# Feed-forward phases: beta staged once per phase in the attention maxima rows for the residual add, plus reordered Vector and Scalar work around masking, folding and the prologue

A Trainium2 kernel in raw Bass, reviewed for correctness before it was run.

## The reference

~~~python
import numpy as np
import jax
import jax.numpy as jnp
def _softmax(x, axis=-1):
    return jax.nn.softmax(x, axis=axis)
def _gelu(x):
    return jax.nn.gelu(x, approximate=True)
def _silu(x):
    return jax.nn.silu(x)
def _sigmoid(x):
    return jax.nn.sigmoid(x)
def _layernorm(x, axis=-1, eps=1e-05):
    m = jnp.mean(x, axis=axis, keepdims=True)
    v = jnp.var(x, axis=axis, keepdims=True)
    return (x - m) / jnp.sqrt(v + eps)
def _scatter_add(tgt, idx, src, axis=0):
    return tgt.at[idx].add(src)
def _segment_sum(src, seg, n):
    return jax.ops.segment_sum(src, seg, n)
kernel_name = 'mk_macaron_d1_jaxref_r4_f77b80'
def setup_inputs(seed: int=0):
    np.random.seed(seed)
    _w = jnp.asarray
    def _L0_attn_setup():
        import jax, jax.numpy as jnp
        import numpy as np
        B, S, D = (4, 512, 256)
        KD, VD = (256, 256)
        key = jax.random.key(seed)
        ks = jax.random.split(key, 9)
        sc_in = 1.0 / np.sqrt(D)
        sc_v = 1.0 / np.sqrt(VD)
        return {'x': jax.random.normal(ks[0], (B, S, D), dtype=jnp.float32), 'Wq': jax.random.normal(ks[1], (KD, D), dtype=jnp.float32) * sc_in, 'bq': jax.random.normal(ks[2], (KD,), dtype=jnp.float32) * 0.01, 'Wk': jax.random.normal(ks[3], (KD, D), dtype=jnp.float32) * sc_in, 'bk': jax.random.normal(ks[4], (KD,), dtype=jnp.float32) * 0.01, 'Wv': jax.random.normal(ks[5], (VD, D), dtype=jnp.float32) * sc_in, 'bv': jax.random.normal(ks[6], (VD,), dtype=jnp.float32) * 0.01, 'Wo': jax.random.normal(ks[7], (D, VD), dtype=jnp.float32) * sc_v, 'bo': jax.random.normal(ks[8], (D,), dtype=jnp.float32) * 0.01}
    _L0_attn_in = _L0_attn_setup()
    def _L0_ffn_setup():
        import jax, jax.numpy as jnp
        import numpy as np
        B, S, D = (4, 512, 256)
        P = 9
        DM = D // 4
        EPS = 1e-05
        def _mix(x, mix_kernel):
            xp = jnp.pad(x, ((0, 0), (1, 1), (0, 0)))
            return mix_kernel[0] * xp[:, :-2] + mix_kernel[1] * xp[:, 1:-1] + mix_kernel[2] * xp[:, 2:]
        def _layernorm(h, gamma, beta):
            mu = jnp.mean(h, axis=-1, keepdims=True)
            var = jnp.var(h, axis=-1, keepdims=True)
            return (h - mu) * jax.lax.rsqrt(var + EPS) * gamma + beta
        key = jax.random.key(seed)
        ks = jax.random.split(key, 12)
        sc_in = 1.0 / np.sqrt(D)
        sc_mid = 1.0 / np.sqrt(DM)
        return {'x': jax.random.normal(ks[0], (B, S, D), dtype=jnp.float32), 'mix_kernel': jax.random.normal(ks[1], (3, D), dtype=jnp.float32) * 0.5, 'W1': jax.random.normal(ks[2], (P, D, DM), dtype=jnp.float32) * sc_in, 'b1': jnp.zeros((P, DM), dtype=jnp.float32), 'W2': jax.random.normal(ks[3], (P, DM, D), dtype=jnp.float32) * sc_mid, 'b2': jnp.zeros((P, D), dtype=jnp.float32), 'Wo1': jax.random.normal(ks[4], (D, DM), dtype=jnp.float32) * sc_in, 'bo1': jnp.zeros((DM,), dtype=jnp.float32), 'Wo2': jax.random.normal(ks[5], (DM, P), dtype=jnp.float32) * sc_mid, 'bo2': jnp.zeros((P,), dtype=jnp.float32), 'gamma': jnp.ones((D,), dtype=jnp.float32), 'beta': jnp.zeros((D,), dtype=jnp.float32)}
    _L0_ffn_in = _L0_ffn_setup()
    _d = {'L0_attn_x': _L0_attn_in['x'], 'L0_attn_Wq': _L0_attn_in['Wq'], 'L0_attn_bq': _L0_attn_in['bq'], 'L0_attn_Wk': _L0_attn_in['Wk'], 'L0_attn_bk': _L0_attn_in['bk'], 'L0_attn_Wv': _L0_attn_in['Wv'], 'L0_attn_bv': _L0_attn_in['bv'], 'L0_attn_Wo': _L0_attn_in['Wo'], 'L0_attn_bo': _L0_attn_in['bo'], 'L0_ffn_mix_kernel': _L0_ffn_in['mix_kernel'], 'L0_ffn_W1': _L0_ffn_in['W1'], 'L0_ffn_b1': _L0_ffn_in['b1'], 'L0_ffn_W2': _L0_ffn_in['W2'], 'L0_ffn_b2': _L0_ffn_in['b2'], 'L0_ffn_Wo1': _L0_ffn_in['Wo1'], 'L0_ffn_bo1': _L0_ffn_in['bo1'], 'L0_ffn_Wo2': _L0_ffn_in['Wo2'], 'L0_ffn_bo2': _L0_ffn_in['bo2'], 'L0_ffn_gamma': _L0_ffn_in['gamma'], 'L0_ffn_beta': _L0_ffn_in['beta']}
    _x0 = _d['L0_attn_x']
    _d['L0_attn_x'] = jax.random.normal(jax.random.fold_in(jax.random.key(seed), 1), (2, 4096, 256), dtype=_x0.dtype)
    del _x0
    return _d
def reference(L0_attn_x, L0_attn_Wq, L0_attn_bq, L0_attn_Wk, L0_attn_bk, L0_attn_Wv, L0_attn_bv, L0_attn_Wo, L0_attn_bo, L0_ffn_mix_kernel, L0_ffn_W1, L0_ffn_b1, L0_ffn_W2, L0_ffn_b2, L0_ffn_Wo1, L0_ffn_bo1, L0_ffn_Wo2, L0_ffn_bo2, L0_ffn_gamma, L0_ffn_beta):
    def _L0_attn_ref(x, Wq, bq, Wk, bk, Wv, bv, Wo, bo):
        import jax, jax.numpy as jnp
        import numpy as np
        B, S, D = (4, 512, 256)
        KD, VD = (256, 256)
        q = jnp.einsum('bsd,kd->bsk', x, Wq) + bq
        k = jnp.einsum('bsd,kd->bsk', x, Wk) + bk
        v = jnp.einsum('bsd,vd->bsv', x, Wv) + bv
        scores = jnp.einsum('bqk,bsk->bqs', q, k) / jnp.sqrt(jnp.float32(KD))
        sign_mask = jnp.sign(scores)
        sign_mask = sign_mask + (sign_mask == 0).astype(jnp.float32)
        seq = scores.shape[-1]
        causal = jnp.tril(jnp.ones((seq, seq), dtype=bool))
        masked = jnp.where(causal, scores * sign_mask, -jnp.inf)
        weights = jax.nn.softmax(masked, axis=2)
        out = jnp.einsum('bqs,bsv->bqv', weights, v)
        return jnp.einsum('bqv,dv->bqd', out, Wo) + bo
    def _L0_ffn_ref(x, mix_kernel, W1, b1, W2, b2, Wo1, bo1, Wo2, bo2, gamma, beta):
        import jax, jax.numpy as jnp
        import numpy as np
        B, S, D = (4, 512, 256)
        P = 9
        DM = D // 4
        EPS = 1e-05
        def _mix(x, mix_kernel):
            xp = jnp.pad(x, ((0, 0), (1, 1), (0, 0)))
            return mix_kernel[0] * xp[:, :-2] + mix_kernel[1] * xp[:, 1:-1] + mix_kernel[2] * xp[:, 2:]
        def _layernorm(h, gamma, beta):
            mu = jnp.mean(h, axis=-1, keepdims=True)
            var = jnp.var(h, axis=-1, keepdims=True)
            return (h - mu) * jax.lax.rsqrt(var + EPS) * gamma + beta
        x_mixed = _mix(x, mix_kernel)
        h = jnp.einsum('bsd,pdm->bspm', x_mixed, W1) + b1
        stacked_paths = jnp.einsum('bspm,pmd->bspd', h, W2) + b2
        scores = jnp.tanh(x_mixed @ Wo1 + bo1) @ Wo2 + bo2
        idx = jnp.argmax(scores, axis=-1)
        weights = jax.nn.one_hot(idx, P, dtype=stacked_paths.dtype)
        collapsed = jnp.einsum('bspd,bsp->bsd', stacked_paths, weights)
        return _layernorm(x + collapsed, gamma, beta)
    x = L0_attn_x
    x = x + 0.5 * _L0_ffn_ref(_layernorm(x, axis=-1), L0_ffn_mix_kernel, L0_ffn_W1, L0_ffn_b1, L0_ffn_W2, L0_ffn_b2, L0_ffn_Wo1, L0_ffn_bo1, L0_ffn_Wo2, L0_ffn_bo2, L0_ffn_gamma, L0_ffn_beta)
    x = x + _L0_attn_ref(_layernorm(x, axis=-1), L0_attn_Wq, L0_attn_bq, L0_attn_Wk, L0_attn_bk, L0_attn_Wv, L0_attn_bv, L0_attn_Wo, L0_attn_bo)
    x = x + 0.5 * _L0_ffn_ref(_layernorm(x, axis=-1), L0_ffn_mix_kernel, L0_ffn_W1, L0_ffn_b1, L0_ffn_W2, L0_ffn_b2, L0_ffn_Wo1, L0_ffn_bo1, L0_ffn_Wo2, L0_ffn_bo2, L0_ffn_gamma, L0_ffn_beta)
    return x
_drawn_inputs = setup_inputs
def setup_inputs(seed=0):
    import zlib
    import numpy as np
    out = dict(_drawn_inputs(seed))
    spreads = {'L0_ffn_b1': (0.0, 0.1),
     'L0_ffn_b2': (0.0, 0.1),
     'L0_ffn_bo1': (0.0, 0.1),
     'L0_ffn_bo2': (0.0, 0.1),
     'L0_ffn_gamma': (1.0, 0.2),
     'L0_ffn_beta': (0.0, 0.1)}
    factors = {'L0_attn_bq': 47.499, 'L0_attn_bk': 30.766, 'L0_attn_bv': 2.688, 'L0_attn_bo': 3.399}
    for name, (base, spread) in spreads.items():
        noise = np.random.default_rng([zlib.crc32(name.encode()), seed]).standard_normal(out[name].shape)
        drawn = base * np.exp(spread * noise) if base else spread * noise
        out[name] = jnp.asarray(drawn.astype(out[name].dtype))
    for name, factor in factors.items():
        out[name] = (out[name] * factor).astype(out[name].dtype)
    return out
~~~

## The kernel before

This version passed the check below.

Parts that the change does not touch are left out, as marked.

~~~python
import concourse.bass as bass
from concourse import mybir
from contextlib import ExitStack
F32 = mybir.dt.float32
F16 = mybir.dt.float16
BF16 = mybir.dt.bfloat16
ALU = mybir.AluOpType
ACT = mybir.ActivationFunctionType
AX = mybir.AxisListType
P = 128
B, S, D = 2, 4096, 256
NP, DM = 9, 64
DC = D // P
TT = 512
SUB = TT // P
NTT = B * S // TT
NT = S // TT
HC = (DM + NP * DM) // P
EPS = 1e-5
XS = 64.0
WS = 64.0
QS = 32.0
BETA = 1.0 / 16
US = 2.0 ** -19
P_LOG = 8.317766166719343
MASKED = -1e30
SETS = 7
EARLY = 5
RING = 10
STATS, ROWS, MIX, ROUTE, HIDDEN = 6, 5, 3, 2, 1
FIRST = ROUTE + 1
GROUPS = ((0, 2), (2, 2), (4, 1))
GROUP_OF = (0, 0, 1, 1, 2)
LAST = HC - 1
XBUF = 3
MASKS = 3
MASK_LOADS = 3
def macaron(nc, x, Wq, bq, Wk, bk, Wv, bv, Wo, bo, mix, W1, b1, W2, b2, Wo1, bo1, Wo2, bo2,
            gamma, beta, out):
    x1 = nc.dram_tensor("x1_scratch", (B, S, D), F32, kind="Internal").ap()
    x2 = nc.dram_tensor("x2_scratch", (B, S, D), F32, kind="Internal").ap()
    oh_d = nc.dram_tensor("oh_scratch", (2, 2 * NP, TT), F16, kind="Internal").ap()
# ... lines 43 to 46 left out
    with ctx:
        def sb(name, shape, dt=F32):
            return ctx.enter_context(nc.sbuf_tensor(name, shape, dt))
        def sem(name):
            return ctx.enter_context(nc.semaphore(name))
# ... lines 52 to 66 left out
        NTC = S + 2
# ... lines 68 to 77 left out
        X_AT = RING * SUB * TT - NT * SUB * D
        assert f1.at <= X_AT
        X = R1[:, X_AT:]
        N = R3[:, :]
# ... lines 82 to 89 left out
        hlo = f2.take(2 * HC * TT, F16)
        a1, a2, a3 = Region(R1), Region(R2), Region(R3)
        ring = a1.take(RING * SUB * TT)
        KT_hi = a2.take(DC * S, F16)
        KT_lo = a2.take(DC * S, F16)
        KV_hi = a2.take(S // P * D, F16)
        KV_lo = a2.take(S // P * D, F16)
        q_hi = a3.take(2 * DC * TT, F16)
        q_lo = a3.take(2 * DC * TT, F16)
        pf = a3.take(2 * TT)
        p_hi = a3.take(SUB * TT, F16)
        p_lo = a3.take(SUB * TT, F16)
        U_hi = a3.take(DC * TT, F16)
        U_lo = a3.take(DC * TT, F16)
        xr = a3.take(SUB * D)
        rows_in = [cols(X, i * SUB * D, SUB * D) for i in range(EARLY)]
        rows_in += [a3.take(SUB * D)] * (NT - EARLY)
        xr_beside = rows_in[NT - 1]
        run_max = sb("run_max", [P, TT])
        max_row = sb("max_row", [P, TT])
        max_col = sb("max_col", [P, SUB])
        rden = sb("rden", [P, SUB])
        w1_hi = sb("w1_hi", [P, DC, HC * P], F16)
        w1_lo = sb("w1_lo", [P, DC, HC * P], F16)
        w2_hi = sb("w2_hi", [P, HC, D], F16)
        w2_lo = sb("w2_lo", [P, HC, D], F16)
        w2_twice = sb("w2_twice", [P, D], F16)
        wqk_hi = sb("wqk_hi", [P, DC, D], F16)
        wqk_lo = sb("wqk_lo", [P, DC, D], F16)
        wvo_hi = sb("wvo_hi", [P, DC, D + 8], F16)
        wvo_lo = sb("wvo_lo", [P, DC, D + 8], F16)
        wo2 = sb("wo2", [DM + 1, NP])
        b1c = sb("b1c", [P, HC])
        bo1c = sb("bo1c", [DM, 1])
        kmix = sb("kmix", [P, DC, 3])
        gamma_b = sb("gamma_b", [P, D])
        beta_b = sb("beta_b", [P, D])
        bo_b = sb("bo_b", [P, D])
        ident = sb("ident", [P, P])
# ... lines 129 to 154 left out
        PS = ctx.enter_context(nc.psum_tensor("PS", [P, 8, TT], F32))
        H_BANKS = 3
# ... lines 157 to 162 left out
        attention_weights_in = sem("attention_weights_in")
        pool_const, fold_step, folded, woT_psum = sem("pool_const"), sem("fold_step"), sem("folded"), sem("woT_psum")
        fold_sums_done, wqk_hi_done, fold_done = sem("fold_sums_done"), sem("wqk_hi_done"), sem("fold_done")
        woT_done, wqk_psum, wvo_psum = sem("woT_done"), sem("wqk_psum"), sem("wvo_psum")
        x_in = [sem(f"x_in{i}") for i in range(NT)]
        kmix_ready, w1_step, w2_step = sem("kmix_ready"), sem("w1_step"), sem("w2_step")
        w1_ready, w2_ready = sem("w1_ready"), sem("w2_ready")
        n_stat, n_var, n_eps, n_rstd, n_neg, n_shift, n_done = (
            sem("n_" + s) for s in ("stat", "var", "eps", "rstd", "neg", "shift", "done"))
        a_stat, a_var, a_eps, a_rstd, a_neg, a_part, a_shift, a_done = (
            sem("a_" + s) for s in ("stat", "var", "eps", "rstd", "neg", "part", "shift", "done"))
        nT_psum, nT_done, edges_set = sem("nT_psum"), sem("nT_done"), sem("edges_set")
        xa_done, mix_part, mix_done = sem("xa_done"), sem("mix_part"), sem("mix_done")
        xhi_done, xlo_done = sem("xhi_done"), sem("xlo_done")
        h0_psum, h_psum, hb_done, tanh_done = sem("h0_psum"), sem("h_psum"), sem("hb_done"), sem("tanh_done")
        route_psum, route_step, oh_done = sem("route_psum"), sem("route_step"), sem("oh_done")
        ohT_psum, ohT_done, oh_stored, mask_in = sem("ohT_psum"), sem("ohT_done"), sem("oh_stored"), [sem(f"mask_in{i}") for i in range(MASKS)]
        hm_done, hhi_done, hlo_done = sem("hm_done"), sem("hhi_done"), sem("hlo_done")
        third_cleared = sem("third_cleared")
        pair_done, w2_paired = sem("pair_done"), sem("w2_paired")
        o_psum, y_done, sq_done, r_eps, r_rstd = (sem("o_psum"), sem("y_done"), sem("sq_done"), sem("r_eps"),
                                                  sem("r_rstd"))
        scaled_done, xb_done, x1_done, stored = sem("scaled_done"), sem("xb_done"), sem("x1_done"), sem("stored")
        last_psum, last_y, last_sq, last_eps = sem("last_psum"), sem("last_y"), sem("last_sq"), sem("last_eps")
        last_rstd, last_scaled, last_added = sem("last_rstd"), sem("last_scaled"), sem("last_added")
        last_stored = [sem(f"last_stored{u}") for u in range(SUB)]
        a_hi, a_lo, aT_psum, aT_hi, aT_lo = sem("a_hi"), sem("a_lo"), sem("aT_psum"), sem("aT_hi"), sem("aT_lo")
        q_psum, q_hi_done, spare_free = sem("q_psum"), sem("q_hi_done"), [sem("spare_free0"), sem("spare_free1")]
        s_psum, abs_done, tri_done, max_done = sem("s_psum"), sem("abs_done"), sem("tri_done"), sem("max_done")
        maxT_psum, maxrow_psum = sem("maxT_psum"), sem("maxrow_psum")
        sub_done, exp_done, phi_done, plo_done = sem("sub_done"), sem("exp_done"), sem("phi_done"), sem("plo_done")
        u_hi_done, wvo_step = sem("u_hi_done"), sem("wvo_step")
        pv_done, u_done, out_psum, rden_done = sem("pv_done"), sem("u_done"), sem("out_psum"), sem("rden_done")
        a_in = sem("a_in")
        f_in = [sem(f"f_in{i}") for i in range(EARLY)]
        f_stat, f_var, f_eps, f_rstd, f_neg, f_shift, f_scaled = (
            sem("f_" + s) for s in ("stat", "var", "eps", "rstd", "neg", "shift", "scaled"))
# ... lines 200 to 204 left out
        POOL_CONSTS = NP + 6
# ... lines 206 to 208 left out
        BLOCKS = SUB * NT * (NT + 1) // 2
# ... lines 210 to 221 left out
        SPARE = 2 * NT
        def has_next(j, n):
            return not isinstance(j, int) or j + n < NT
        KEYS = 3
# ... lines 226 to 229 left out
        SPARE_BANK = 6
# ... lines 231 to 237 left out
        def is_int(j, value):
            return isinstance(j, int) and j == value
        def rows4(a):
            return a.rearrange("p (u d) -> p u d", u=SUB)
        def dram_tile(a, i):
# ... lines 243 to 247 left out
        AHEAD_KEYS = 3
        LATE_BANK = 4
        last_banks = PS[:, 4:6, :]
        AHEAD_ROWS = 2
        ROW_BANKS = (6, 7, 0, 1)
# ... lines 253 to 275 left out
        def mix_on(ph, t):
            return on(t) and not (ph == 1 and t == 0)
        def x_rows(t):
            return cols(X, t % NT * SUB * D, SUB * D)
        def n_rows(t):
# ... lines 281 to 302 left out
        FIRST_SET = 2
        assert FIRST_SET + EARLY == SETS
        FOLD = NTT - ROWS
# ... lines 306 to 323 left out
        def _(sp):
# ... lines 325 to 358 left out
            def ffn(ph, src, dst):
                def load_rows(t):
                    sp.dma_start(rows4(x_rows(t)), dram_tile(src, t)).then_inc(x_in[t % NT], 16)
                def spread(t):
                    g = use(ph, t)
# ... lines 364 to 371 left out
                    if g % MASKS == MASKS - 1:
                        sp.wait_ge(third_cleared, ph + 1)
                    sp.wait_ge(oh_stored, 16 * (g + 1))
                    sp.dma_start(m[DM:P, :, :], there[0:NP:2, :].unsqueeze(0).to_broadcast([DM, HC, TT]))\
# ... lines 376 to 379 left out
                def store(t):
                    g = use(ph, t)
                    sp.wait_ge(x1_done, 16 * (g + 1))
                    if g >= 1:
                        sp.wait_ge(stored, 16 * g)
                    sp.dma_start(dram_tile(dst, t), rows4(n_rows(t))).then_inc(stored, 16)
                def store_by_rows(t):
                    for u in range(SUB):
# ... lines 388 to 394 left out
                for t in turns():
                    if on(t + ROUTE):
                        spread(t + ROUTE)
                    if ph == 1 and t == -ROUTE:
                        last = B * NT - 1
                        sp.wait_ge(x2_sums, SUB * last + SUB)
                        sp.dma_start(dram_tile(x2_t, last), rows4(xr)).then_inc(x2_stored, 16)
                    if ph == 0 and t == 1:
                        load_attention_weights()
# ... lines 404 to 414 left out
            def load_first(src, i, tiles):
                for t in tiles:
                    sp.dma_start(rows4(rows_in[t]), dram_tile(src, i + t)).then_inc(f_in[t], 16)
            def attention(b):
                def load_keys(t):
                    sp.dma_start(rows4(rows_in[t]), dram_tile(x1_t, b * NT + t)).then_inc(a_in, 16)
                def load_residual(j, rows=xr):
                    s = b * NT + j
                    if rows is xr:
                        sp.wait_ge(x2_stored, 16 * (s - 1 if is_int(j, NT - 1) else s) + 1)
                    sp.dma_start(rows4(rows), dram_tile(x1_t, s)).then_inc(xr_in, 16)
                def store(j, rows=xr):
                    s = b * NT + j
                    sp.wait_ge(x2_sums, SUB * s + SUB)
                    sp.dma_start(dram_tile(x2_t, s), rows4(rows)).then_inc(x2_stored, 16)
                sp.wait_ge(stored, 16 * NTT)
                sp.wait_ge(x2_stored, 16 * (b * NT) + 1)
# ... lines 432 to 457 left out
                if b == B - 1:
                    sp.wait_ge(pv_done, blocks(sp, b, NT - 1, 2) + SUB)
                    for t in range(EARLY, NT):
                        sp.dma_start(rows4(x_rows(t)), dram_tile(x2_t, t)).then_inc(x_in[t % NT], 16)
                else:
                    store(NT - 1)
# ... lines 464 to 472 left out
        def _(pool):
            g = nc.gpsimd
            g.memset(th[DM:DM + 1, :], 1.0).then_inc(pool_const, 1)
            pool.wait_ge(pool_const, 1)
            g.memset(ident[:, :], 0.0).then_inc(pool_const, 1)
            g.memset(tri[:, :], 0.0).then_inc(pool_const, 1)
            g.memset(half[:, :], -0.5).then_inc(pool_const, 1)
            for e in range(NP):
                g.memset(prio[:, :, e:e + 1], float(NP - e)).then_inc(pool_const, 1)
            pool.wait_ge(pool_const, NP + 4)
            g.affine_select(out=ident[:, :], in_=ident[:, :], compare_op=ALU.not_equal, fill=1.0,
                            base=0, pattern=[[-1, P]], channel_multiplier=1).then_inc(pool_const, 1)
            g.affine_select(out=tri[:, :], in_=tri[:, :], compare_op=ALU.is_ge, fill=MASKED,
                            base=0, pattern=[[1, P]], channel_multiplier=-1).then_inc(pool_const, 1)
            def inverse_root(var_ready, eps_done, rstd_done, i, value, scale=1.0):
                wait_apart(pool, var_ready, value)
                g.tensor_scalar(veps[:, i, :], mv[:, i, :, 1], scale ** -2, EPS * scale ** -2, ALU.mult, ALU.add)\
                    .then_inc(eps_done, 1)
                pool.wait_ge(eps_done, value)
                g.tensor_tensor(rstd[:, i, :], veps[:, i, :], half[:, :], ALU.pow).then_inc(rstd_done, 1)
            def norm_scale(value, i, sems, scale=1.0):
                var_ready, eps_done, rstd_done, neg_done, shift_done = sems
                inverse_root(var_ready, eps_done, rstd_done, i, value, scale)
                g.tensor_scalar(neg[:, i, :], mv[:, i, :, 0], -1.0, None, ALU.mult).then_inc(neg_done, 1)
                wait_apart(pool, neg_done, value)
                pool.wait_ge(rstd_done, value)
                g.tensor_tensor(shift[:, i, :], neg[:, i, :], rstd[:, i, :], ALU.mult).then_inc(shift_done, 1)
            def ffn(ph):
                def result_scale(t):
                    k = use(ph, t)
                    pool.wait_ge(sq_done, k + 1)
                    g.tensor_scalar(y_var[:, :], y_sq[:, :], 1.0 / D, EPS, ALU.mult, ALU.add).then_inc(r_eps, 1)
                    pool.wait_ge(r_eps, k + 1)
                    if k >= 1:
                        pool.wait_ge(scaled_done, k)
                    g.tensor_tensor(y_rstd[:, :], y_var[:, :], half[:, :], ALU.pow).then_inc(r_rstd, 1)
                def residual(t):
                    k = use(ph, t)
                    if ph == 0 and t == 0:
                        pool.wait_ge(w2_ready, 1)
                    pool.wait_ge(n_done, k + 1)
                    if k >= 1:
                        pool.wait_ge(xb_done, 16 * k)
                    g.dma_start(rows4(x_rows(t)), beta_b[:, :].unsqueeze(1).to_broadcast([P, SUB, D]),
                                accum_op=ALU.add).then_inc(xb_done, 16)
                def mixed_low(t):
                    at = use(ph, t) % XBUF * DC * TT
                    pool.wait_ge(xhi_done, use(ph, t) + 1)
                    g.tensor_tensor(cols(xlo, at, DC * TT), xm, cols(xhi, at, DC * TT), ALU.subtract)\
                        .then_inc(xlo_done, 1)
                def residual_added(t):
                    k = use(ph, t)
                    pool.wait_ge(scaled_done, k + 1)
                    pool.wait_ge(xb_done, 16 * (k + 1))
                    if k >= 1:
                        pool.wait_ge(x1_done, 16 * k)
                    g.dma_start(n_rows(t), x_rows(t), accum_op=ALU.add).then_inc(x1_done, 16)
                def row_scale(u):
                    pool.wait_ge(last_sq, u + 1)
                    g.tensor_scalar(last_var_s[:, u:u + 1], y_sq[:, u:u + 1], 1.0 / D, EPS, ALU.mult, ALU.add)\
                        .then_inc(last_eps, 1)
                    pool.wait_ge(last_eps, u + 1)
                    g.tensor_tensor(last_rstd_s[:, u:u + 1], last_var_s[:, u:u + 1], half[:, u:u + 1], ALU.pow)\
                        .then_inc(last_rstd, 1)
                def turn(t):
# ... lines 538 to 553 left out
                    if on(t + STATS) and not early(ph, t + STATS):
                        k = use(ph, t + STATS)
                        if k >= 2:
                            pool.wait_ge(n_done, k - 1)
                        norm_scale(counted(ph, t + STATS) + 1, rows_set(ph, t + STATS),
                                   (n_var, n_eps, n_rstd, n_neg, n_shift))
# ... lines 560 to 565 left out
            def attention(b):
                def key_scale(t, i):
                    if t > EARLY:
                        pool.wait_ge(a_done, b * (NT - EARLY) + t - EARLY)
                    value = b * (NT - EARLY) + t - EARLY + 1
                    norm_scale(value, i, (a_var, a_eps, a_rstd, a_neg, a_part), scale=XS)
                    wait_apart(pool, a_part, value)
                    g.tensor_scalar(shift[:, i, :], shift[:, i, :], XS * BETA, None, ALU.add).then_inc(a_shift, 1)
                def key_low(t):
                    pool.wait_ge(a_hi, b * NT + t + 1)
                    g.tensor_tensor(cols(KV_lo, t * SUB * D, SUB * D), rows_in[t], cols(KV_hi, t * SUB * D, SUB * D),
                                    ALU.subtract).then_inc(a_lo, 1)
                for t in range(1, EARLY):
                    pool.wait_ge(max_done, blocks(pool, b, 2 if t < EARLY - 1 else 3, 0))
                    key_low(t)
                for t in range(EARLY, NT):
                    key_scale(t, FIRST_SET)
                    key_low(t)
                pool.wait_ge(a_done, (b + 1) * (NT - EARLY))
                first_scales(b + 1, range(EARLY))
            def first_scales(n, tiles):
                for t in tiles:
                    value, i = n * EARLY + t + 1, FIRST_SET + t
                    norm_scale(value, i, (f_var, f_eps, f_rstd, f_neg, f_shift))
                    g.tensor_scalar(key_rstd[:, t, :], rstd[:, i, :], XS, None, ALU.mult)
                    wait_apart(pool, f_shift, value)
                    g.tensor_scalar(key_shift[:, t, :], shift[:, i, :], XS, XS * BETA, ALU.mult, ALU.add)\
                        .then_inc(f_scaled, 1)
# ... lines 594 to 598 left out
        def _(dve):
# ... lines 600 to 630 left out
            def w2_lows():
                dve.wait_ge(w2_step, 4)
                v.scalar_tensor_tensor(out=w2l, in0=w2_s, scalar=WS, in1=w2h, op0=ALU.mult, op1=ALU.subtract)\
                    .then_inc(w2_ready, 1)
            def fold_offsets():
                dve.wait_ge(attention_weights_in, 16 * ATTENTION_LOADS)
# ... lines 637 to 642 left out
                v.scalar_tensor_tensor(out=off_s[:, 0:3 * DC], in0=off_s[:, 0:3 * DC], scalar=-1.0 / D,
                                       in1=bqkv_s[:, 0:3 * DC], op0=ALU.mult, op1=ALU.add).then_inc(fold_step, 1)
            def fold_products():
                dve.wait_ge(wqk_hi_done, 1)
# ... lines 647 to 710 left out
            def clear_third():
                v.memset(mask_chunk(MASKS - 1, 0)[0:DM, :], 0.0).then_inc(third_cleared, 1)
            def result_scaled(ph, t):
                dve.wait_ge(r_rstd, use(ph, t) + 1)
# ... lines 715 to 723 left out
            def output(s, u, rows=xr):
# ... lines 725 to 730 left out
                v.scalar_tensor_tensor(out=cols(rows, u * D, D), in0=banks[:, u % 2, 0:D],
                                       scalar=rden[:, u:u + 1], in1=cols(rows, u * D, D),
                                       op0=ALU.mult, op1=ALU.add).then_inc(x2_done, 1)
            def output_sums(s, u, rows):
                dve.wait_ge(x2_done, SUB * s + u + 1)
                v.bn_stats(sums_at(s, u), cols(rows, u * D, D)).then_inc(x2_sums, 1)
            def ffn(ph):
# ... lines 738 to 774 left out
                def row_added(t, u):
# ... lines 776 to 779 left out
                    dve.wait_ge(last_scaled, u + 1)
                    v.tensor_tensor(at, at, cols(x_rows(t), u * D, D), ALU.add).then_inc(last_added, 1)
                def last_turns(t):
                    result(t - 1)
# ... lines 784 to 787 left out
                    row_result(t, 2)
                    dve.wait_ge(xb_done, 16 * (use(ph, t) + 1))
                    row_added(t, 0)
                    row_added(t, 1)
# ... lines 792 to 799 left out
                def route(t, step):
# ... lines 801 to 814 left out
                    if step == 4:
                        dve.wait_ge(route_step, k + 4)
                        v.tensor_tensor(oh[:, :, :, :], r_pr[:, :, :].unsqueeze(2).to_broadcast([P, SUB, 2, NP]),
                                        r_top[:, :].unsqueeze(2).unsqueeze(3).to_broadcast([P, SUB, 2, NP]),
                                        ALU.is_equal).then_inc(oh_done, 1)
                def masked(t, c):
                    g = use(ph, t)
                    at = masked_chunk(t, c)
# ... lines 823 to 832 left out
                    else:
                        dve.wait_ge(h_psum, (HC - 1) * g + c)
                        v.scalar_tensor_tensor(out=at, in0=ps_h[:, h_bank[g, c], :], scalar=b1c[:, c:c + 1],
                                               in1=mask_chunk(g, c), op0=ALU.add, op1=ALU.mult).then_inc(hm_done, 1)
                def masked_low(t, i):
                    c, n = GROUPS[i]
# ... lines 839 to 845 left out
                def turn(t):
# ... lines 847 to 852 left out
                    if ph == 1 and scaled_late(ph, t - 2):
                        result_scaled(ph, t - 2)
                    if choice:
                        route(t + ROUTE, 0)
                    if mix:
                        mixed_before(ph, t + MIX, 0)
                    if choice:
                        route(t + ROUTE, 1)
                    if mix:
                        mixed_before(ph, t + MIX, 1)
                    if choice:
                        route(t + ROUTE, 2)
                    if mix:
                        mixed_behind(ph, t + MIX, 0)
                    if choice:
                        route(t + ROUTE, 3)
                    if mix:
                        mixed_behind(ph, t + MIX, 1)
                    if choice:
                        route(t + ROUTE, 4)
                    if here:
                        masked(t + HIDDEN, 0)
                    if ph == 0 and t == FOLD + 3:
                        fold_products()
                    if here:
                        masked(t + HIDDEN, 1)
                    if ph == 0 and t >= 2 and (t - 2) % NT < EARLY:
                        added_sums(t - 2)
                    if here:
                        masked(t + HIDDEN, 2)
                        masked(t + HIDDEN, 3)
                    if here:
                        masked_low(t + HIDDEN, 0)
                        masked(t + HIDDEN, 4)
                    if last and not left_over(ph, t - 1) and not scaled_late(ph, t - 1):
                        result_scaled(ph, t - 1)
                    if here:
                        masked_low(t + HIDDEN, 1)
                        if by_rows(ph, t + HIDDEN):
                            masked_low(t + HIDDEN, 2)
                    for k in first_of(ph, t):
                        first_moments(0, k)
                    if last and ph == 0 and scaled_late(ph, t - 1):
                        result_scaled(ph, t - 1)
                    if rows:
                        if ph == 0:
                            for u in range(SUB):
                                input_sum(t + STATS, u)
                        input_moments(t + STATS)
# ... lines 902 to 916 left out
                if ph == 0:
# ... lines 918 to 930 left out
                    w2_lows()
                    dve.wait_ge(w2_ready, 1)
                    clear_third()
                    sums(4)
# ... lines 935 to 971 left out
            def attention(b):
# ... lines 973 to 1009 left out
                def score_max(j, m, i, diagonal, before, ring_m):
# ... lines 1011 to 1018 left out
                    if isinstance(m, int) and m == 0 and i == 0:
                        v.tensor_copy(run_max[:, :], cols(ring, at, TT)).then_inc(max_done, 1)
                    else:
                        dve.wait_ge(max_done, n)
                        v.tensor_tensor(run_max[:, lo:], run_max[:, lo:], cols(ring, at, TT - lo), ALU.max)\
                            .then_inc(max_done, 1)
                def shifted(i, diagonal, ring_n):
                    lo = i * P if diagonal else 0
                    at = ring_n + i * TT + lo
                    v.tensor_tensor(cols(ring, at, TT - lo), cols(ring, at, TT - lo), max_row[:, lo:], ALU.subtract)\
                        .then_inc(sub_done, 1)
                def p_low(i, diagonal, before):
                    lo = i * P if diagonal else 0
# ... lines 1032 to 1092 left out
                def step(j):
# ... lines 1094 to 1096 left out
                    dve.wait_ge(maxT_psum, s + 1)
                    v.tensor_reduce(max_col[:, :], rows4(ps_x[:, 0, :]), AX.X, ALU.max).then_inc(spare_free[0], 1)
                    def first(i):
                        if has_o(j) and i == 1:
# ... lines 1101 to 1155 left out
                    elif has_o(j):
                        group(one_by_one(nxt, j, False) if more else [], (j, j - 1, False), last_pair)
                    if is_int(j, 0):
                        group(beginning(True), (j, j, True), diagonal, shifted_ahead=True)
                    else:
                        group(one_by_one(nxt, nxt, True) if more else [], (j, j, True), diagonal)
                if b == 0:
                    key_lows(0)
                    key_lows(1)
                    result_scaled(0, NTT - 2)
                    for c in range(DC):
                        q_low(0, c)
                    key_lows(2)
                    key_rows(3)
                    for c in range(DC):
                        q_low(1, c)
                    key_rows(4)
                    result_scaled(0, NTT - 1)
                    group(one_by_one(0, 0, True), None, lambda i: None)
                    key_lows(3)
                    rows_low(0)
                    key_lows(4)
                else:
                    maxima = superblock(0, 0, True)
                    weighted_low(-1)
                    for i in range(2):
                        score_max(*maxima[i])
                    output(s_last, 0)
                    output(s_last, 1)
                    score_max(*maxima[2])
                    score_max(*maxima[3])
                    key_rows(AHEAD_KEYS + 1)
                    output(s_last, 2)
                    output(s_last, 3)
                    rows_low(0)
                    for c in range(DC):
                        keyT_low(AHEAD_KEYS, c, LATE_BANK)
# ... lines 1193 to 1202 left out
        def _(act):
            a = nc.scalar
            act.sem_inc(abs_done, SUB)
            nT_v = nT.rearrange("p (c s) -> p c s", c=DC)
            def normalised(ph, t):
                g, i = use(ph, t), rows_set(ph, t)
                if early(ph, t):
# ... lines 1210 to 1261 left out
            def ffn(ph):
                def scores(t):
                    g = use(ph, t)
                    h = ps_h[:, h_bank[g, 0], :]
# ... lines 1266 to 1280 left out
                def pair_weights():
                    act.wait_ge(w2_ready, 1)
                    a.activation(w2_twice[0:DM, :], w2_hi[DM:P, 0, :], ACT.Copy)
                    a.activation(w2_twice[DM:P, :], w2_hi[DM:P, 0, :], ACT.Copy)
# ... lines 1285 to 1304 left out
                                           bias=off_s[:, i:i + 1])
                    ins.then_inc(folded, 1)
                def fold_woT():
                    act.wait_ge(woT_psum, 1)
                    a.activation(wo_t, PS[:, 6, :], ACT.Copy).then_inc(woT_done, 1)
                def fold_wqk_high():
                    act.wait_ge(wqk_psum, 1)
                    a.activation(wqk_hi[:, :, :].rearrange("p c d -> p (c d)"), PS[:, 7, :], ACT.Copy, scale=WS)\
                        .then_inc(wqk_hi_done, 1)
                def fold(t):
                    if t == FOLD - 1:
                        fold_sums(range(2))
                    if t == FOLD:
                        fold_sums(range(2, 3 * DC))
                    if t == FOLD + 2:
                        fold_wqk_high()
                def turn(t):
                    here, choice, mix, last = on(t + HIDDEN), on(t + ROUTE), mix_on(ph, t + MIX), on(t - 1)
                    if choice:
                        scores(t + ROUTE)
                    if mix:
                        middle(ph, t + MIX)
                    if ph == 0 and t == NTT - 1:
                        first_key_rows(0)
                        first_key_rows(1)
                    if last and by_rows(ph, t - 1):
                        row_squares(t - 1)
                    elif last and not (ph == 0 and t == NTT):
                        squares(ph, t - 1)
                    if rows_on(ph, t + ROWS):
                        normalised(ph, t + ROWS)
                    if ph == 0 and t == FOLD + 2:
                        fold_centred()
                        fold_woT()
                    if mix:
                        x_high(ph, t + MIX)
                    if choice:
                        one_hot(t + ROUTE)
                    if here:
                        masked_high(t + HIDDEN, 0)
                        masked_high(t + HIDDEN, 1)
# ... lines 1346 to 1350 left out
                if ph == 0:
                    normalised(ph, 0)
                    normalised(ph, 1)
                    transposed(ph, 0)
                    act.wait_ge(kmix_ready, 1)
                    middle(ph, 0)
                    transposed(ph, 1)
                    x_high(ph, 0)
                    normalised(ph, 2)
                    middle(ph, 1)
                    act.wait_ge(w1_ready, 1)
                    scores(0)
                    transposed(ph, 2)
                    normalised(ph, 3)
                else:
                    middle(ph, 1)
                    scores(0)
                    normalised(ph, 2)
                    one_hot(0)
                    transposed(ph, 2)
                    normalised(ph, 3)
                if ph == 0:
                    one_hot(0)
                x_high(ph, 1)
                transposed(ph, 3)
                middle(ph, 2)
                scores(1)
                normalised(ph, 4)
                if ph == 0:
                    one_hot(1)
                    x_high(ph, 2)
                else:
                    x_high(ph, 2)
                    one_hot(1)
                if ph == 0:
                    pair_weights()
                masked_high(0, 0)
                masked_high(0, 1)
                masked_high(0, 2)
                transposed(ph, 4)
                for t in range(NTT + 1):
                    turn(t)
            def attention(b):
                def key_row(t, u, b=b):
                    rows = rows_in[t]
                    if u == 0:
                        act.wait_ge(f_scaled, b * EARLY + t + 1)
                        act.wait_ge(f_in[t], 16 * (b + 1))
                    ins = a.activation(cols(rows, u * D, D), cols(rows, u * D, D), ACT.Identity,
                                       bias=key_shift[:, t, u:u + 1], scale=key_rstd[:, t, u:u + 1])
                    if u == SUB - 1:
                        ins.then_inc(a_rows[t], 1)
                def key_rows(t):
                    rows = rows_in[t if isinstance(t, int) else NT - 1]
                    first = isinstance(t, int) and t < EARLY
                    if first:
                        act.wait_ge(f_scaled, b * EARLY + t + 1)
                        scales, shifts, done = key_rstd[:, t, :], key_shift[:, t, :], a_rows[t]
                    else:
                        act.wait_ge(a_shift, b * (NT - EARLY) + t - EARLY + 1)
# ... lines 1411 to 1438 left out
                def probability(i, diagonal, before, ring_n):
# ... lines 1440 to 1442 left out
                    act.wait_ge(plo_done, k + 1)
                    act.wait_ge(sub_done, k + 1)
                    a.activation(p, cols(ring, ring_n + i * TT + lo, TT - lo), ACT.Exp)\
                        .then_inc(exp_done, 1)
# ... lines 1447 to 1496 left out
                def step(j):
                    more, more2 = has_next(j, 1), has_next(j, 2)
                    def maxima():
                        act.wait_ge(maxrow_psum, b * NT + j + 1)
                        a.activation(max_row[:, :], ps_x[:, 1, :], ACT.Copy, bias=-P_LOG).then_inc(spare_free[1], 1)
                    def first(i):
                        if i == 1:
# ... lines 1504 to 1576 left out
        def _(pe):
# ... lines 1578 to 1661 left out
            def ffn(ph):
                def route(t):
# ... lines 1664 to 1666 left out
                    ins.then_inc(route_psum, 1)
                def choice(t):
                    pe.wait_ge(oh_done, use(ph, t) + 1)
                    if use(ph, t) >= 1:
# ... lines 1671 to 1718 left out
                def turn(t):
# ... lines 1720 to 1723 left out
                    if ph == 0 and t == 0:
                        pe.wait_ge(w2_ready, 1)
                        pe.wait_ge(w2_paired, 1)
                    if choose:
# ... lines 1728 to 1788 left out
            def attention(b):
# ... lines 1790 to 1795 left out
                def query(j, k, c):
                    pe.wait_ge(spare_free[c], k + 1)
                    split_product(ps_x[:, c, :],
                                  [((wqk_hi[:, d, c * P:(c + 1) * P], wqk_lo[:, d, c * P:(c + 1) * P]),
                                    (cols(KT_hi, d * S + j * TT, TT), cols(KT_lo, d * S + j * TT, TT)))
                                   for d in range(DC)], True, True).then_inc(q_psum, 1)
                def scores(before, m, i, q, diagonal):
                    lo = i * P if diagonal else 0
                    pe.wait_ge(abs_done, before + i + 1)
# ... lines 1805 to 1834 left out
                def next_keys(m, i):
                    if m == 3 and i < DC:
                        pe.wait_ge(abs_done, (b + 1) * BLOCKS + SUB)
                        keys(0, i, ahead_key_bank(0) , b + 1)
                    if m == 4 and i < DC:
# ... lines 1840 to 1980 left out
_INS = ["L0_attn_x", "L0_attn_Wq", "L0_attn_bq", "L0_attn_Wk", "L0_attn_bk", "L0_attn_Wv", "L0_attn_bv", "L0_attn_Wo",
        "L0_attn_bo", "L0_ffn_mix_kernel", "L0_ffn_W1", "L0_ffn_b1", "L0_ffn_W2", "L0_ffn_b2", "L0_ffn_Wo1",
        "L0_ffn_bo1", "L0_ffn_Wo2", "L0_ffn_bo2", "L0_ffn_gamma", "L0_ffn_beta"]
def kernel(**inputs):
# ... lines 1985 to 1989 left out
    for name in _INS:
        a = _np.ascontiguousarray(inputs[name])
        arrays[f"in_{name}"] = a
        args.append(nc.dram_tensor(f"in_{name}", a.shape, mybir.dt.from_np(a.dtype), kind="ExternalInput").ap())
    out = nc.dram_tensor("out_0", (B, S, D), F32, kind="ExternalOutput").ap()
# ... lines 1995 to 1998 left out
~~~

## The change

The residual add used to read `beta_b` through a broadcast pattern in an accumulating DMA for every tile. Now each phase expands beta once into a full-width row buffer, `shifts`, and every tile adds that buffer with a plain wide transfer. The buffer shares memory with `run_max` and `max_row`, which only attention uses, so no space is added. On the Vector engine the hidden-chunk masking moves ahead of the weight fold and the row sums, and on the Scalar engine `scores(2)`, `transposed` and `normalised` move earlier, so that the Tensor engine waits less.

~~~diff
--- before.py
+++ after.py
@@ -104,10 +104,11 @@
         xr = a3.take(SUB * D)
         rows_in = [cols(X, i * SUB * D, SUB * D) for i in range(EARLY)]
         rows_in += [a3.take(SUB * D)] * (NT - EARLY)
         xr_beside = rows_in[NT - 1]
-        run_max = sb("run_max", [P, TT])
-        max_row = sb("max_row", [P, TT])
+        maxima_rows = sb("maxima_rows", [P, 2 * TT])
+        run_max, max_row = cols(maxima_rows, 0, TT), cols(maxima_rows, TT, TT)
+        shifts = maxima_rows[:, :]
         max_col = sb("max_col", [P, SUB])
         rden = sb("rden", [P, SUB])
         w1_hi = sb("w1_hi", [P, DC, HC * P], F16)
         w1_lo = sb("w1_lo", [P, DC, HC * P], F16)
@@ -177,9 +178,9 @@
         h0_psum, h_psum, hb_done, tanh_done = sem("h0_psum"), sem("h_psum"), sem("hb_done"), sem("tanh_done")
         route_psum, route_step, oh_done = sem("route_psum"), sem("route_step"), sem("oh_done")
         ohT_psum, ohT_done, oh_stored, mask_in = sem("ohT_psum"), sem("ohT_done"), sem("oh_stored"), [sem(f"mask_in{i}") for i in range(MASKS)]
         hm_done, hhi_done, hlo_done = sem("hm_done"), sem("hhi_done"), sem("hlo_done")
-        third_cleared = sem("third_cleared")
+        third_cleared, shifts_set = sem("third_cleared"), sem("shifts_set")
         pair_done, w2_paired = sem("pair_done"), sem("w2_paired")
         o_psum, y_done, sq_done, r_eps, r_rstd = (sem("o_psum"), sem("y_done"), sem("sq_done"), sem("r_eps"),
                                                   sem("r_rstd"))
         scaled_done, xb_done, x1_done, stored = sem("scaled_done"), sem("xb_done"), sem("x1_done"), sem("stored")
@@ -507,15 +508,20 @@
                         pool.wait_ge(scaled_done, k)
                     g.tensor_tensor(y_rstd[:, :], y_var[:, :], half[:, :], ALU.pow).then_inc(r_rstd, 1)
                 def residual(t):
                     k = use(ph, t)
-                    if ph == 0 and t == 0:
-                        pool.wait_ge(w2_ready, 1)
+                    if t == 0:
+                        if ph == 0:
+                            pool.wait_ge(w2_ready, 1)
+                        else:
+                            pool.wait_ge(sub_done, B * BLOCKS)
+                        g.dma_start(rows4(shifts), beta_b[:, :].unsqueeze(1).to_broadcast([P, SUB, D]))\
+                            .then_inc(shifts_set, 16)
+                        pool.wait_ge(shifts_set, 16 * (ph + 1))
                     pool.wait_ge(n_done, k + 1)
                     if k >= 1:
                         pool.wait_ge(xb_done, 16 * k)
-                    g.dma_start(rows4(x_rows(t)), beta_b[:, :].unsqueeze(1).to_broadcast([P, SUB, D]),
-                                accum_op=ALU.add).then_inc(xb_done, 16)
+                    g.dma_start(x_rows(t), shifts, accum_op=ALU.add).then_inc(xb_done, 16)
                 def mixed_low(t):
                     at = use(ph, t) % XBUF * DC * TT
                     pool.wait_ge(xhi_done, use(ph, t) + 1)
                     g.tensor_tensor(cols(xlo, at, DC * TT), xm, cols(xhi, at, DC * TT), ALU.subtract)\
@@ -871,17 +877,16 @@
                     if choice:
                         route(t + ROUTE, 4)
                     if here:
                         masked(t + HIDDEN, 0)
+                    if here:
+                        masked(t + HIDDEN, 1)
+                        masked(t + HIDDEN, 2)
+                        masked(t + HIDDEN, 3)
                     if ph == 0 and t == FOLD + 3:
                         fold_products()
-                    if here:
-                        masked(t + HIDDEN, 1)
                     if ph == 0 and t >= 2 and (t - 2) % NT < EARLY:
                         added_sums(t - 2)
-                    if here:
-                        masked(t + HIDDEN, 2)
-                        masked(t + HIDDEN, 3)
                     if here:
                         masked_low(t + HIDDEN, 0)
                         masked(t + HIDDEN, 4)
                     if last and not left_over(ph, t - 1) and not scaled_late(ph, t - 1):
@@ -1170,8 +1175,9 @@
                     for c in range(DC):
                         q_low(1, c)
                     key_rows(4)
                     result_scaled(0, NTT - 1)
+                    dve.wait_ge(xb_done, 16 * NTT)
                     group(one_by_one(0, 0, True), None, lambda i: None)
                     key_lows(3)
                     rows_low(0)
                     key_lows(4)
@@ -1319,9 +1325,9 @@
                     if t == FOLD + 2:
                         fold_wqk_high()
                 def turn(t):
                     here, choice, mix, last = on(t + HIDDEN), on(t + ROUTE), mix_on(ph, t + MIX), on(t - 1)
-                    if choice:
+                    if choice and t > 0:
                         scores(t + ROUTE)
                     if mix:
                         middle(ph, t + MIX)
                     if ph == 0 and t == NTT - 1:
@@ -1366,10 +1372,10 @@
                     middle(ph, 1)
                     scores(0)
                     normalised(ph, 2)
                     one_hot(0)
+                    normalised(ph, 3)
                     transposed(ph, 2)
-                    normalised(ph, 3)
                 if ph == 0:
                     one_hot(0)
                 x_high(ph, 1)
                 transposed(ph, 3)
@@ -1385,10 +1391,11 @@
                 if ph == 0:
                     pair_weights()
                 masked_high(0, 0)
                 masked_high(0, 1)
+                transposed(ph, 4)
+                scores(2)
                 masked_high(0, 2)
-                transposed(ph, 4)
                 for t in range(NTT + 1):
                     turn(t)
             def attention(b):
                 def key_row(t, u, b=b):
~~~

## The check

The check is the build for the chip, then a run in the instruction-level simulator with its race detector on. The run must end, and the outputs must be finite and agree with the reference within bounds. The ways it can end:

A. it passes
B. a data race: two accesses to the same memory (SBUF, PSUM or DRAM) that nothing orders, a PSUM bank conflict among them
C. a semaphore race: a wait that different increments can meet, or an increment or clear that is not ordered with a wait and can change what the wait sees
D. deadlock or hang: instructions wait on each other for ever, whether the build finds the cycle, the simulator stops, or the run times out
E. NaN or inf turns up in an output or on the way
F. wrong values: finite, but they differ from the reference by more than the check allows
G. a read of memory that was never written or still holds another tile's data, or an access out of bounds
H. the build refuses the kernel: no space, an operand or instruction that the hardware rules do not allow, or a check of the builder such as low-precision accumulation
I. the chip stops the program with an error

## The review, before the run

**Shared buffer, sizes.** `maxima_rows` is [P, 2*TT] = 1024 fp32 columns, and SUB*D = 4*256 = 1024. `rows4(shifts)` therefore matches the broadcast beta, and `x_rows(t)` matches `shifts`. Total SBUF is unchanged. `run_max` and `max_row` become column views, and the visible uses only slice them. One semaphore is added; the visible ones number about 125 of the 256 on the core, of which some are reserved.

**Phase 0 fill.** Pool waits `w2_ready`, the same guard that preceded the old read of `beta_b`. It then fills `shifts` and waits `shifts_set` >= 16 before the first accumulate, so the read after write is ordered by full completion. Nothing visible touches these rows earlier.

**Phase 0 to attention.** The last reader is the DMA of `residual(15)`, which brings `xb_done` to 16*16 = 256. Pool waits `xb_done` 16*k before each issue, so 256 means all sixteen are complete. The Vector engine now has `dve.wait_ge(xb_done, 16 * NTT)` immediately before `group(one_by_one(0, 0, True), ...)`, where `run_max` is first written. The earlier calls there (`key_lows`, `q_low`, `key_rows`, `result_scaled`) do not appear to touch the maxima. The Scalar write of `max_row` waits `maxrow_psum`, which follows from `run_max` through the Tensor engine. `residual(15)` itself waits only for `n_done` and earlier DMAs, and the Vector and Scalar work that Pool waits for ahead of it also comes before this wait, so this wait closes no cycle.

**Attention to phase 1.** Pool waits `sub_done` >= B*BLOCKS = 2*144 = 288.
- `shifted` is the last reader of `max_row` and increments once per block. The Scalar wait `sub_done, k + 1` shows that the count starts without credit.
- The Tensor reads of `run_max` precede `maxT_psum`, hence `max_col`, `max_row` and the subtraction.
- 288 therefore covers every attention access.
- Pool reaches this wait after finishing `attention(B - 1)`. The final subtractions should need nothing from Pool's phase 1 work. Then `shifts_set` >= 32 orders the second fill.

**DMA form.** [P, 1024] += [P, 1024] is the form `residual_added` already uses, on the Pool queue as accumulation requires. Source and destination do not overlap, and each element is named once. Each residual add still computes x + beta.

**Vector order.** `masked` 1 to 3 now precede `fold_products` and `added_sums`.
- `added_sums(t - 2)` waits for an older tile, so running later is harmless. It still precedes `first_moments`.
- `fold_products` at turn 14 reads the fold banks. It could deadlock only if the Tensor engine needed its result before h chunks 1 to 3 of tile 15. The fold results (`wqk`, `wvo`) serve attention, and row tiles stop entering at t = FOLD = 11, so banks 6 and 7 should not be needed by that turn's hidden products.

**Scalar order.** `scores(2)` is issued once per phase, because `choice and t > 0` removes it from turn 0.
- It needs `h0_psum` of tile 2. `x_high(ph, 2)` comes earlier in the prologue.
- Its h bank is freed by Vector `masked` work on tile 0, not by `masked_high(0, 2)`.
- A cycle needs the Tensor engine to issue the output product of tile 0 before h0 of tile 2, or the transpose of tile 4 after that output.
- `masked_high(0, 0)` still precedes `scores(2)`, so an ordering inherited from chunk 0 survives.

**Phase 1 swap.** `normalised(3)` now precedes `transposed(2)`. Its row slot lies in the region attention used. `one_hot(0)` still comes first and waits for the Tensor engine's one-hot transpose, which should follow the last probability product. `n_done` keeps its order.

**Least trusted place.** The moved `scores(2)` and `transposed(ph, 4)` ahead of `masked_high(0, 2)`, because the Tensor engine's turn is not shown. Next is any hidden scratch use of the old maxima buffers during phase 0, for example for `wo_t`.

A 71%, B 9%, C 2%, D 11%, E 1%, F 2%, G 1%, H 2%, I 1%

Forecast: A

## The result

The version passed the check. It also gave the right result on a Trainium2 chip.

## An earlier try

An earlier version of this change failed with a data race:

~~~text
RaceCondition: Single-core race (core 0)
WRITE(maxima_rows) without proper synchronization with prior op READ(maxima_rows) that updates xb_done to 256, but this WRITE only waited on xb_done >= 240. The prior op is SDMA packets on SWDGE queue 0 (qPoolDynamic) engines 0,1,2,3,4,5,6,7,8,9,10,11,12,13,14,15 (#30 on engine 0).
Prior Instruction I-1114 :  PL DMACopy wait:S[xb_done]>=240 out=[dt.float32@R1_set+19456:[[20480, 128], [1, 1024]]] in=[dt.float32@maxima_rows_set:[[1024, 128], [1, 1024]]] queue=qPoolDynamic mode=Copy oob_is_err=True cce_op=AluOpType.add single_packet=False ant_dge_precooked=False  update:S[xb_done]+=16
Current Instruction I-2890 : DVE TensorCopy wait:S[tri_done]>=1 out=[dt.float32@maxima_rows_set:[[1024, 128], [1, 512]]] in=[dt.float32@R1_set:[[20480, 128], [1, 512]]]  update:S[max_done]++1
~~~

From that version to this one:

~~~diff
--- before.py
+++ after.py
@@ -1170,18 +1170,19 @@
                     result_scaled(0, NTT - 2)
                     for c in range(DC):
                         q_low(0, c)
                     key_lows(2)
                     key_rows(3)
                     for c in range(DC):
                         q_low(1, c)
                     key_rows(4)
                     result_scaled(0, NTT - 1)
+                    dve.wait_ge(xb_done, 16 * NTT)
                     group(one_by_one(0, 0, True), None, lambda i: None)
                     key_lows(3)
                     rows_low(0)
                     key_lows(4)
                 else:
                     maxima = superblock(0, 0, True)
                     weighted_low(-1)
                     for i in range(2):
                         score_max(*maxima[i])
~~~

## Which parts matter

Each of these was run through the same check:

- the change without its part at lines 181 to 512 (from `third_cleared = sem("third_cleared")`) of the kernel before: read memory that it had not written, or went out of bounds ("RuntimeError: Attempt to read data for sbuf tensor maxima_rows (id: 9) accessed memory that's uninitialized")
- the change without its part at lines 516 to 517 (from `g.dma_start(rows4(x_rows(t)), beta_b[:, :].unsqueeze(1).to_broadcast([`) of the kernel before: passed the check
- the change without its part at lines 875 to 1174 (from `if ph == 0 and t == FOLD + 3:`) of the kernel before: failed with a data race ("RaceCondition: Single-core race (core 0) / WRITE(maxima_rows) without proper synchronization with prior op READ(maxima_rows) that updates xb_done to 256, but this WRITE only waited on xb_done >= 240. The prior op is SDMA packets on SWDGE queue 0 (qPoolDynamic) engines 0,1,2,3,4,5,6,7,8,9,10,11,12,13,14,15 (#30 on engine 0). / Prior Instruction I-1114 :  PL DMACopy wait:S[xb_done]>=240 out=[dt.float32@R1_set+19456:[[20480, 128], [1, 1024]]] in=[dt.float32@maxima_rows_set:[[1024, 128], [1, 1024]]] queue=qPoolDynamic mode=Copy oob_is_err=True cce_op=AluOpTy")

## Why

**Shared rows, phase 0 to attention.** `shifts` is all 1024 columns of `maxima_rows`, and `run_max` is columns 0 to 511. The reader is the residual add, `g.dma_start(x_rows(t), shifts, accum_op=ALU.add)`. The next writer is the Vector engine's `v.tensor_copy(run_max[:, :], cols(ring, at, TT))` for the first block.

`NTT` is 2*4096/512 = 16, and each add raises `xb_done` by 16. The add that takes it to 256 is therefore the sixteenth, tile 15, and it is issued after a wait for 16*15 = 240. The race report agrees. Its destination offset 19456 is `X_AT` (10*4*512 - 8*4*256 = 12288) plus 7*1024, the slot of `x_rows(15)`.

`dve.wait_ge(xb_done, 16 * NTT)` stands just before `group(one_by_one(0, 0, True), None, lambda i: None)` and closes the pair. The earlier try differs from this version by that one line and failed with a data race: the copy into `maxima_rows` had only `xb_done` >= 240 behind it. Everything the Vector engine had waited for by then proved fifteen adds complete and left the sixteenth open.

The run without lines 875 to 1174 gave the same race. That run drops the Vector reorder as well as the wait. The earlier try drops the wait alone, so the wait is what decides.

**Filling before the first add.** `residual` at t == 0 copies the broadcast beta into `shifts` and waits `shifts_set`, 16 in phase 0 and 32 in phase 1, before any add. The part at lines 181 to 512 contains this. Without it the run stopped on a read of uninitialised `maxima_rows`. The wait on the full count matters in its own right: the Trainium skill's "DMA: Bandwidth & Descriptors" says that queue order does not make one DMA's writes visible to a later one, and that the completion semaphore does. A version with the fill but without that wait was not run.

**Attention to phase 1.** The second fill waits `sub_done` >= `B * BLOCKS` = 2*144 = 288. `shifted`, the last visible reader of `max_row`, increments once per block. Going by `maxT_psum` and `maxrow_psum`, a transpose of `run_max` precedes the `max_row` that `shifted` reads, so 288 covers both halves. Taken by itself, a smaller count would not prove the last reads of `max_row` complete. That was not run.

**Values.** The new add and the old one put the same beta on the same rows. Leaving out lines 516 to 517, which keeps the broadcast form and leaves the filled buffer unused, also passed. The wide form is therefore not needed for correctness.

**Engine order.** `masked` 1 to 3 now all stand before `fold_products` and `added_sums`. `scores(2)` moves into the prologue and is dropped from turn 0 by `if choice and t > 0`, so it still runs once per phase. `transposed(ph, 4)` and, in phase 1, `normalised(ph, 3)` move earlier. The full version ended with right values, so none of these orders closes a cycle. No run isolates the Scalar moves, and the Tensor engine's turn is mostly left out, so the exact line that keeps each move safe is not settled. Losing `and t > 0` would issue `scores(2)` twice and disturb its semaphore counts; that was not run.

The evidence does not show whether the change saves time.

## On a chip

The simulator pass leaves real timing open, above all DMA landings against Vector writes to `maxima_rows`; the run on a Trainium2 chip reported above gave the right result, which shows that run and not every timing. The waits are for full counts (`16 * NTT`, `16 * (ph + 1)`), and only a full count says that all data has landed, according to the Trainium skill's "DMA: Bandwidth & Descriptors".

## The review in hindsight

The review was right, and the deciding step is in its phase 0 to attention paragraph. It names `residual(15)` as the last reader, counts `xb_done` to 256, and places the new Vector wait before the first write of `run_max`. The earlier try shows that exactly this pair raced when the wait was absent.

The review checked that the wait suffices and closes no cycle. It did not ask what the Vector engine would have known without it; the report's 240 answers that.

Its fill check also held: "Nothing visible touches these rows earlier" goes with the uninitialised read that appears once the fill is left out. The 288 count for `sub_done` was worked out properly.

It put least trust in `scores(2)` and `transposed(ph, 4)` because the Tensor engine's turn is not printed. That caution was fair, and the run ended without a deadlock.

## What to carry to other kernels

When a buffer is given a second use in another phase, find, at each change of use in either direction, the last reader of the use that ends and the first writer of the one that begins, and require that the read is ordered before the write: by a wait for the reader's final count on the writer's own path, or by a chain of waits or an explicit drain that gives the same order. A count one step short, here 240 against 256, leaves the last read open, and is a race unless something else orders that read before the write. Check also that the new use fills the buffer, and waits for the full DMA count, before its first read.
